# Shorter start and tail for the fused group-norm and quantised convolution kernel: split first load and last store, earlier first statistics, reordered scalar and Pool pipelines

A Trainium2 kernel in raw Bass, reviewed for correctness before it was run.

## The reference

~~~python
import numpy as np
import jax
import jax.numpy as jnp
def _softmax(x, axis=-1):
    return jax.nn.softmax(x, axis=axis)
def _gelu(x):
    return jax.nn.gelu(x, approximate=True)
def _silu(x):
    return jax.nn.silu(x)
def _sigmoid(x):
    return jax.nn.sigmoid(x)
def _layernorm(x, axis=-1, eps=1e-05):
    m = jnp.mean(x, axis=axis, keepdims=True)
    v = jnp.var(x, axis=axis, keepdims=True)
    return (x - m) / jnp.sqrt(v + eps)
def _scatter_add(tgt, idx, src, axis=0):
    return tgt.at[idx].add(src)
def _segment_sum(src, seg, n):
    return jax.ops.segment_sum(src, seg, n)
kernel_name = 'mk_conv_preact_d1_conv_nchw1024_r2_cbe761'
def setup_inputs(seed: int=0):
    np.random.seed(seed)
    _w = jnp.asarray
    def _rec_inputs():
        import jax
        import jax.numpy as jnp
        _gk = jax.random.key(seed)
        x = -8.268e-05 + 0.9999 * jax.random.normal(jax.random.fold_in(_gk, 1), (32, 512, 28, 28), jnp.float32)
        return x
    x = _rec_inputs()
    def _L0_conv_setup():
        import jax, jax.numpy as jnp
        import numpy as np
        GROUPS = 4
        WEIGHT_LEVELS = 16
        ACT_LEVELS = 16
        BN_EPS = 1e-05
        def ste_round(v):
            return v + jax.lax.stop_gradient(jnp.round(v) - v)
        key = jax.random.key(seed)
        k_x, k_w = jax.random.split(key)
        B, C, H, W = (32, 512, 28, 28)
        Cg = C // GROUPS
        x = jax.random.normal(k_x, (B, C, H, W), dtype=jnp.float32)
        weight = jax.random.normal(k_w, (C, Cg), dtype=jnp.float32) * 0.05
        return {'x': x, 'weight': weight, 'lW': jnp.float32(-0.15), 'uW': jnp.float32(0.15), 'lA': jnp.float32(-2.0), 'uA': jnp.float32(2.0), 'gamma': jnp.ones((C,), jnp.float32), 'beta': jnp.zeros((C,), jnp.float32), 'running_mean': jnp.zeros((C,), jnp.float32), 'running_var': jnp.ones((C,), jnp.float32)}
    _L0_conv_all = _L0_conv_setup()
    _L0_conv_in = {k: v for k, v in _L0_conv_all.items() if k in ('weight', 'lW', 'uW', 'lA', 'uA', 'gamma', 'beta', 'running_mean', 'running_var')}
    del _L0_conv_all
    return {'x': x, 'L0_conv_weight': _L0_conv_in['weight'], 'L0_conv_lW': _L0_conv_in['lW'], 'L0_conv_uW': _L0_conv_in['uW'], 'L0_conv_lA': _L0_conv_in['lA'], 'L0_conv_uA': _L0_conv_in['uA'], 'L0_conv_gamma': _L0_conv_in['gamma'], 'L0_conv_beta': _L0_conv_in['beta'], 'L0_conv_running_mean': _L0_conv_in['running_mean'], 'L0_conv_running_var': _L0_conv_in['running_var']}
def reference(x, L0_conv_weight, L0_conv_lW, L0_conv_uW, L0_conv_lA, L0_conv_uA, L0_conv_gamma, L0_conv_beta, L0_conv_running_mean, L0_conv_running_var):
    import jax
    import jax.numpy as jnp
    def _L0_conv_ref(x, weight, lW, uW, lA, uA, gamma, beta, running_mean, running_var):
        import jax, jax.numpy as jnp
        import numpy as np
        GROUPS = 4
        WEIGHT_LEVELS = 16
        ACT_LEVELS = 16
        BN_EPS = 1e-05
        def ste_round(v):
            return v + jax.lax.stop_gradient(jnp.round(v) - v)
        B, C, H, W = x.shape
        G = GROUPS
        Cg = C // G
        identity = x
        perm = jnp.concatenate([jnp.arange(1, G), jnp.arange(1)])
        xg = x.reshape(B, G, Cg, H, W)[:, perm]
        xa = jnp.clip((xg - lA) / (uA - lA), 0.0, 1.0)
        xa = ste_round(xa * (ACT_LEVELS - 1)) / (ACT_LEVELS - 1)
        wq = jnp.clip((weight - lW) / (uW - lW), 0.0, 1.0)
        wq = ste_round(wq * (WEIGHT_LEVELS - 1)) / (WEIGHT_LEVELS - 1)
        wq = (wq - 0.5) * 2.0
        wg = wq.reshape(G, Cg, Cg)
        y = jnp.einsum('bgihw,goi->bgohw', xa, wg).reshape(B, C, H, W)
        inv = gamma / jnp.sqrt(running_var + BN_EPS)
        y = y * inv[None, :, None, None] + (beta - running_mean * inv)[None, :, None, None]
        y = jax.nn.relu(y)
        return y + identity
    def _gn(v, G=32, eps=1e-05):
        B_, C_, H_, W_ = v.shape
        g = v.reshape(B_, G, C_ // G, H_, W_)
        m = jnp.mean(g, axis=(2, 3, 4), keepdims=True)
        s = jnp.var(g, axis=(2, 3, 4), keepdims=True)
        return ((g - m) / jnp.sqrt(s + eps)).reshape(v.shape)
    def _ln_c(v, eps=1e-06):
        m = jnp.mean(v, axis=1, keepdims=True)
        s = jnp.var(v, axis=1, keepdims=True)
        return (v - m) / jnp.sqrt(s + eps)
    def _ln_t(v, eps=1e-05):
        m = jnp.mean(v, axis=-1, keepdims=True)
        s = jnp.var(v, axis=-1, keepdims=True)
        return (v - m) / jnp.sqrt(s + eps)
    def _to_tokens(v):
        B_, C_, H_, W_ = v.shape
        return v.reshape(B_, C_, H_ * W_).transpose(0, 2, 1)
    def _from_tokens(t, like):
        B_, C_, H_, W_ = like.shape
        return t.transpose(0, 2, 1).reshape(B_, C_, H_, W_)
    x = x + _L0_conv_ref(_gn(x), L0_conv_weight, L0_conv_lW, L0_conv_uW, L0_conv_lA, L0_conv_uA, L0_conv_gamma, L0_conv_beta, L0_conv_running_mean, L0_conv_running_var)
    return x
_drawn_inputs = setup_inputs
def setup_inputs(seed=0):
    import zlib
    import numpy as np
    out = dict(_drawn_inputs(seed))
    spreads = {'L0_conv_gamma': (1.0, 0.2),
     'L0_conv_beta': (0.0, 0.28),
     'L0_conv_running_mean': (0.0, 0.271),
     'L0_conv_running_var': (1.0, 0.2)}
    factors = {}
    for name, (base, spread) in spreads.items():
        noise = np.random.default_rng([zlib.crc32(name.encode()), seed]).standard_normal(out[name].shape)
        drawn = base * np.exp(spread * noise) if base else spread * noise
        out[name] = jnp.asarray(drawn.astype(out[name].dtype))
    for name, factor in factors.items():
        out[name] = (out[name] * factor).astype(out[name].dtype)
    return out
~~~

## The kernel before

This version passed the check below.

~~~python
from contextlib import ExitStack
import concourse.bass as bass
from concourse import mybir
ALU = mybir.AluOpType
ACT = mybir.ActivationFunctionType
F32 = mybir.dt.float32
BF16 = mybir.dt.bfloat16
I16 = mybir.dt.int16
P = 128
CONV_GROUPS = 4
NORM_GROUPS = 32
NORM_EPS = 1e-5
BN_EPS = 1e-5
LEVELS = 16
TOP = float(LEVELS - 1)
RING = 4
PARTS = 3
Y_ON_POOL = 3
AHEAD = 2
DMA = 16
def fused_norm_quantised_conv(nc, x, weight, lW, uW, lA, uA, gamma, beta, running_mean, running_var, out):
    B, C, H, W = x.shape
    G = CONV_GROUPS
    HW = H * W
    HALF = HW // 2
    PER_NORM = C // NORM_GROUPS
    SUBSETS = 4
    COUNT = HW // SUBSETS
    PAIRS = PER_NORM * SUBSETS
    assert C == G * P and B % RING == 0 and HALF <= nc.vector.BN_STATS_FMAX and HALF % 2 == 0
    TRIPS = B // RING
    x_v = x.rearrange("(t j) (g p) h w -> t j p g (h w)", p=P, j=RING)
    out_v = out.rearrange("(t j) (g p) h w -> t j p g (h w)", p=P, j=RING)
    with ExitStack() as ctx:
        def sb(name, shape, dtype):
            return ctx.enter_context(nc.sbuf_tensor(name, shape, dtype))
        def ps(name, shape, dtype):
            return ctx.enter_context(nc.psum_tensor(name, shape, dtype))
        def sem(name):
            return ctx.enter_context(nc.semaphore(name))
        xs = sb("xs", [P, RING, G, HW], F32)
        ys = sb("ys", [P, RING, G, HW], F32)
        levels = sb("levels", [P, 2, G, HW], I16)
        codes = sb("codes", [P, 2, G, HW], BF16)
        stats = sb("stats", [P, 2, G, SUBSETS, 3], F32)
        pair_sums = sb("pair_sums", [P, G, 2, 3], F32)
        stat_sums = sb("stat_sums", [P, 2, G, 3], F32)
        gmean = sb("gmean", [P, 2, G], F32)
        dev = sb("dev", [P, G, SUBSETS], F32)
        dev2 = sb("dev2", [P, G, SUBSETS], F32)
        dev2_pairs = sb("dev2_pairs", [P, G, 2], F32)
        dev2_sum = sb("dev2_sum", [P, G], F32)
        std = sb("std", [P, 2, G], F32)
        half_var = sb("half_var", [P, 2, G], F32)
        rough = sb("rough", [P, 2, G], F32)
        newt = sb("newt", [P, 3, G], F32)
        three_halves = sb("three_halves", [P, G], F32)
        rstd = sb("rstd", [P, G], F32)
        mean_q = sb("mean_q", [P, G], F32)
        mean_rstd = sb("mean_rstd", [P, G], F32)
        q_scale = sb("q_scale", [P, 2, G], F32)
        q_bias = sb("q_bias", [P, 2, G], F32)
        y_scale = sb("y_scale", [P, 2, G], F32)
        y_bias = sb("y_bias", [P, 2, G], F32)
        w_raw = sb("w_raw", [P, G, P], F32)
        w_lev = sb("w_lev", [P, G, P], I16)
        w_rest = sb("w_rest", [P, G, P], F32)
        w_t = sb("w_t", [P, PARTS, G, P], BF16)
        rows = sb("rows", [4 * G, P], F32)
        cols = sb("cols", [P, 4, G], F32)
        bounds = sb("bounds", [P, 4], F32)
        w_rng = sb("w_rng", [P, 3], F32)
        a_rng = sb("a_rng", [P, 4], F32)
        bn = sb("bn", [P, 8, G], F32)
        bias_bn = sb("bias_bn", [P, G], F32)
        floor = sb("floor", [P, G], F32)
        eps = sb("eps", [P, 3], F32)
        ident = sb("ident", [P, P], F32)
        avg = sb("avg", [P, P], F32)
        avg_n = sb("avg_n", [P, P], F32)
        prod = ps("prod", [P, 2, 2, 512], F32)
        mean_ps = ps("mean_ps", [P, 512], F32)
        var_ps = ps("var_ps", [P, 512], F32)
        prep_ps = ps("prep_ps", [P, G, P], F32)
        cols_ps = ps("cols_ps", [P, 512], F32)
        x_loaded = [sem(f"x_loaded{j}") for j in range(RING)]
        stored = [sem(f"stored{j}") for j in range(RING)]
        params_in = sem("params_in")
        weights_in = sem("weights_in")
        consts_done = sem("consts_done")
        eps_done = sem("eps_done")
        cols_done = sem("cols_done")
        bn_std_done = sem("bn_std_done")
        bn_var_in = sem("bn_var_in")
        w_scaled = sem("w_scaled")
        w_turned = sem("w_turned")
        w_ready = sem("w_ready")
        params_ready = sem("params_ready")
        prep_step = sem("prep_step")
        consts_step = sem("consts_step")
        stats_done = sem("stats_done")
        stats_summed = sem("stats_summed")
        mean_summed = sem("mean_summed")
        mean_ready = sem("mean_ready")
        dev_ready = sem("dev_ready")
        var_summed = sem("var_summed")
        std_ready = sem("std_ready")
        rough_ready = sem("rough_ready")
        q_ready = sem("q_ready")
        coef_ready = sem("coef_ready")
        coef_step = sem("coef_step")
        quantised = sem("quantised")
        capped = sem("capped")
        y_ready = sem("y_ready")
        y_rest = sem("y_rest")
        multiplied = sem("multiplied")
        final = sem("final")
        def over_images(engine, image):
            for j in range(RING):
                image(0, j)
            with engine.Fori(1, TRIPS - 1) as t:
                for j in range(RING):
                    image(t, j)
            for j in range(RING):
                image(TRIPS - 1, j)
        def later(t, j, by):
            return t + (j + by) // RING, (j + by) % RING
        def inside(t, j, by=0):
            return not isinstance(t, int) or 0 <= RING * t + j + by < B
        block = ctx.enter_context(nc.Block())
        @block.sync
        def _(sync):
            sync.dma_start(xs[:, 0], x_v[0, 0]).then_inc(x_loaded[0], DMA)
            sync.dma_start(w_raw[:], weight.rearrange("(g o) i -> o g i", o=P)).then_inc(weights_in, DMA)
            def load(t, j):
                if inside(t, j, -RING):
                    n = RING * t + j
                    sync.wait_ge(y_rest, n - RING + 1)
                    sync.wait_ge(y_ready, Y_ON_POOL * (n - RING) + Y_ON_POOL)
                sync.dma_start(xs[:, j], x_v[t, j]).then_inc(x_loaded[j], DMA)
            def store(t, j):
                sync.wait_ge(final, G * (RING * t + j) + G)
                sync.dma_start(out_v[t, j], ys[:, j]).then_inc(stored[j], DMA)
            sync.wait_ge(params_in, 8 * DMA)
            for j in range(1, RING):
                load(0, j)
            with sync.Fori(0, TRIPS - 1) as t:
                for j in range(RING):
                    load(t + 1, j)
                    store(t, j)
            for j in range(RING):
                store(TRIPS - 1, j)
            for j in range(RING):
                sync.wait_ge(stored[j], DMA * TRIPS)
        @block.scalar
        def _(act):
            for k, scalar in enumerate((lW, uW, lA, uA)):
                act.dma_start(bounds[:, k:k + 1], scalar.to_broadcast([P, 1])).then_inc(params_in, DMA)
            for k, vec in enumerate((gamma, beta, running_mean, running_var)):
                act.dma_start(rows[k * G:k * G + G, :], vec.rearrange("(g p) -> g p", p=P)).then_inc(params_in, DMA)
            act.wait_ge(eps_done, 1)
            act.wait_ge(bn_var_in, 1)
            nc.scalar.activation(bn[:, 0], cols[:, 3], ACT.Sqrt, bias=eps[:, 1:2]).then_inc(bn_std_done, 1)
            def image(t, j):
                n, par = RING * t + j, j % 2
                act.wait_ge(mean_summed, n + 1)
                nc.scalar.activation(gmean[:, par], mean_ps[:, 0:G], ACT.Identity).then_inc(mean_ready, 1)
                act.wait_ge(var_summed, n + 1)
                nc.scalar.activation(half_var[:, par], var_ps[:, 0:G], ACT.Identity, bias=eps[:, 2:3], scale=0.5)
                nc.scalar.activation(std[:, par], var_ps[:, 0:G], ACT.Sqrt, bias=eps[:, 0:1]).then_inc(std_ready, 1)
                act.wait_ge(q_ready, n + 1)
                if inside(t, j, -2):
                    act.wait_ge(capped, 2 * (n - 2) + 2)
                for g in range(G):
                    src = (g + 1) % G
                    nc.scalar.activation(levels[:, par, g], xs[:, j, src], ACT.Relu,
                                         bias=q_bias[:, par, src:src + 1],
                                         scale=q_scale[:, par, src:src + 1]).then_inc(quantised, 1)
                act.wait_ge(coef_ready, n + 1)
                if inside(t, j, -RING):
                    act.wait_ge(stored[j], DMA * t)
                for g in range(Y_ON_POOL, G):
                    done = nc.scalar.activation(ys[:, j, g], xs[:, j, g], ACT.Identity, bias=y_bias[:, par, g:g + 1],
                                                scale=y_scale[:, par, g:g + 1])
                done.then_inc(y_rest, 1)
            over_images(act, image)
        @block.gpsimd
        def _(pool):
            step = [0]
            def chained(ins):
                step[0] += 1
                ins.then_inc(consts_step, 1)
                pool.wait_ge(consts_step, step[0])
            nc.gpsimd.memset(eps[:, 0:1], NORM_EPS)
            nc.gpsimd.memset(eps[:, 2:3], 0.5 * NORM_EPS)
            nc.gpsimd.memset(three_halves[:], 1.5)
            nc.gpsimd.memset(eps[:, 1:2], BN_EPS).then_inc(eps_done, 1)
            nc.gpsimd.memset(ident[:], 0.0)
            chained(nc.gpsimd.memset(avg[:], 1.0 / PAIRS))
            nc.gpsimd.affine_select(out=ident[:], in_=ident[:], compare_op=ALU.not_equal, fill=1.0, base=0,
                                    pattern=[[-1, P]], channel_multiplier=1)
            blocks = avg[:].rearrange("p (b c) -> p b c", c=PER_NORM)
            chained(nc.gpsimd.affine_select(out=blocks, in_=blocks, compare_op=ALU.is_ge, fill=0.0, base=0,
                                            pattern=[[-PER_NORM, P // PER_NORM], [0, PER_NORM]], channel_multiplier=1))
            chained(nc.gpsimd.affine_select(out=blocks, in_=blocks, compare_op=ALU.is_ge, fill=0.0, base=PER_NORM - 1,
                                            pattern=[[PER_NORM, P // PER_NORM], [0, PER_NORM]], channel_multiplier=-1))
            nc.gpsimd.tensor_scalar(avg_n[:], avg[:], 1.0 / COUNT, None, ALU.mult).then_inc(consts_done, 1)
            pool.wait_ge(params_ready, 1)
            LINKS = 11
            def linked(t, j, k, ins):
                ins.then_inc(coef_step, 1)
                pool.wait_ge(coef_step, LINKS * (RING * t + j) + k)
            def sum_subsets(t, j):
                par = j % 2
                pool.wait_ge(stats_done, RING * t + j + 1)
                linked(t, j, 1, nc.gpsimd.tensor_tensor(pair_sums[:], stats[:, par, :, 0:2], stats[:, par, :, 2:4],
                                                        ALU.add))
                nc.gpsimd.tensor_tensor(stat_sums[:, par], pair_sums[:, :, 0], pair_sums[:, :, 1],
                                        ALU.add).then_inc(stats_summed, 1)
            def deviations(t, j):
                par = j % 2
                pool.wait_ge(mean_ready, RING * t + j + 1)
                linked(t, j, 2, nc.gpsimd.tensor_tensor(dev[:], stats[:, par, :, :, 1],
                                                        gmean[:, par].unsqueeze(2).to_broadcast([P, G, SUBSETS]),
                                                        ALU.subtract))
                linked(t, j, 3, nc.gpsimd.tensor_tensor(dev2[:], dev[:], dev[:], ALU.mult))
                linked(t, j, 4, nc.gpsimd.tensor_tensor(dev2_pairs[:], dev2[:, :, 0:2], dev2[:, :, 2:4], ALU.add))
                nc.gpsimd.tensor_tensor(dev2_sum[:], dev2_pairs[:, :, 0], dev2_pairs[:, :, 1],
                                        ALU.add).then_inc(dev_ready, 1)
            def coefficients(t, j):
                par = j % 2
                pool.wait_ge(rough_ready, RING * t + j + 1)
                linked(t, j, 5, nc.gpsimd.tensor_tensor(newt[:, 0], rough[:, par], rough[:, par], ALU.mult))
                linked(t, j, 6, nc.gpsimd.tensor_tensor(newt[:, 1], newt[:, 0], half_var[:, par], ALU.mult))
                linked(t, j, 7, nc.gpsimd.tensor_tensor(newt[:, 2], three_halves[:], newt[:, 1], ALU.subtract))
                linked(t, j, 8, nc.gpsimd.tensor_tensor(rstd[:], newt[:, 2], rough[:, par], ALU.mult))
                linked(t, j, 9, nc.gpsimd.tensor_tensor(q_scale[:, par], rstd[:], a_rng[:, 2:3].to_broadcast([P, G]),
                                                        ALU.mult))
                linked(t, j, 10, nc.gpsimd.tensor_tensor(mean_q[:], gmean[:, par], q_scale[:, par], ALU.mult))
                nc.gpsimd.tensor_tensor(q_bias[:, par], a_rng[:, 3:4].to_broadcast([P, G]), mean_q[:],
                                        ALU.subtract).then_inc(q_ready, 1)
                linked(t, j, 11, nc.gpsimd.tensor_tensor(mean_rstd[:], gmean[:, par], rstd[:], ALU.mult))
                nc.gpsimd.tensor_tensor(y_bias[:, par], bias_bn[:], mean_rstd[:], ALU.subtract)
                nc.gpsimd.tensor_scalar(y_scale[:, par], rstd[:], 1.0, None, ALU.add).then_inc(coef_ready, 1)
            def affine(t, j, g):
                par = j % 2
                nc.gpsimd.tensor_scalar(ys[:, j, g], xs[:, j, g], y_scale[:, par, g:g + 1], y_bias[:, par, g:g + 1],
                                        ALU.mult, ALU.add).then_inc(y_ready, 1)
            sum_subsets(0, 0)
            deviations(0, 0)
            coefficients(0, 0)
            def image(t, j):
                more = inside(t, j, 1)
                pool.wait_ge(coef_ready, RING * t + j + 1)
                if inside(t, j, -RING):
                    pool.wait_ge(stored[j], DMA * t)
                if more:
                    sum_subsets(*later(t, j, 1))
                    deviations(*later(t, j, 1))
                affine(t, j, 0)
                affine(t, j, 1)
                if more:
                    coefficients(*later(t, j, 1))
                for g in range(2, Y_ON_POOL):
                    affine(t, j, g)
            over_images(pool, image)
        @block.vector
        def _(dve):
            step = [0]
            def chained(ins):
                step[0] += 1
                ins.then_inc(prep_step, 1)
                dve.wait_ge(prep_step, step[0])
            dve.wait_ge(params_in, 8 * DMA)
            nc.vector.tensor_tensor(w_rng[:, 0:1], bounds[:, 1:2], bounds[:, 0:1], ALU.subtract)
            chained(nc.vector.tensor_tensor(a_rng[:, 0:1], bounds[:, 3:4], bounds[:, 2:3], ALU.subtract))
            nc.vector.reciprocal(w_rng[:, 1:2], w_rng[:, 0:1])
            chained(nc.vector.reciprocal(a_rng[:, 1:2], a_rng[:, 0:1]))
            nc.vector.tensor_scalar(a_rng[:, 2:3], a_rng[:, 1:2], TOP, None, ALU.mult)
            nc.vector.tensor_scalar(a_rng[:, 3:4], a_rng[:, 1:2], bounds[:, 2:3], -TOP, ALU.mult, ALU.mult)
            dve.wait_ge(weights_in, DMA)
            chained(nc.vector.tensor_scalar(w_rest[:], w_raw[:], bounds[:, 0:1], w_rng[:, 1:2], ALU.subtract, ALU.mult))
            chained(nc.vector.tensor_scalar(w_rest[:], w_rest[:], 0.0, 1.0, ALU.max, ALU.min))
            chained(nc.vector.tensor_scalar(w_lev[:], w_rest[:], TOP, None, ALU.mult))
            nc.vector.tensor_scalar(w_rest[:], w_lev[:], 2.0, -TOP, ALU.mult, ALU.add)
            dve.wait_ge(cols_done, 1)
            nc.vector.tensor_copy(cols[:], cols_ps[:, 0:4 * G]).then_inc(bn_var_in, 1)
            dve.wait_ge(bn_std_done, 1)
            nc.vector.reciprocal(bn[:, 1], bn[:, 0])
            chained(nc.vector.tensor_scalar(bn[:, 2], cols[:, 3], eps[:, 1:2], None, ALU.add))
            chained(nc.vector.tensor_tensor(bn[:, 3], bn[:, 1], bn[:, 1], ALU.mult))
            chained(nc.vector.tensor_tensor(bn[:, 3], bn[:, 3], bn[:, 2], ALU.mult))
            chained(nc.vector.tensor_scalar(bn[:, 3], bn[:, 3], -0.5, 1.5, ALU.mult, ALU.add))
            chained(nc.vector.tensor_tensor(bn[:, 4], bn[:, 3], bn[:, 1], ALU.mult))
            chained(nc.vector.tensor_tensor(bn[:, 5], bn[:, 4], cols[:, 0], ALU.mult))
            nc.vector.tensor_scalar(bn[:, 6], bn[:, 5], 1.0 / (TOP * TOP), None, ALU.mult)
            chained(nc.vector.tensor_tensor(bn[:, 7], bn[:, 5], cols[:, 2], ALU.mult))
            nc.vector.tensor_tensor(floor[:], bn[:, 7], cols[:, 1], ALU.subtract)
            nc.vector.tensor_tensor(bias_bn[:], cols[:, 1], bn[:, 7], ALU.subtract).then_inc(params_ready, 1)
            for g in range(G):
                scaled = nc.vector.tensor_scalar(w_raw[:, g], w_rest[:, g], bn[:, 6, g:g + 1], None, ALU.mult)
            scaled.then_inc(w_scaled, 1)
            def weight_parts():
                dve.wait_ge(w_turned, 1)
                chained(nc.vector.tensor_copy(w_t[:, 0], prep_ps[:]))
                chained(nc.vector.tensor_tensor(w_rest[:], prep_ps[:], w_t[:, 0], ALU.subtract))
                chained(nc.vector.tensor_copy(w_t[:, 1], w_rest[:]))
                nc.vector.tensor_tensor(w_t[:, 2], w_rest[:], w_t[:, 1], ALU.subtract).then_inc(w_ready, 1)
            def image_stats(t, j, g):
                if g == 0:
                    dve.wait_ge(x_loaded[j], DMA * t + DMA)
                for h in range(2):
                    two = stats[:, j % 2, g, 2 * h:2 * h + 2].rearrange("p s k -> p (s k)")
                    done = nc.vector.bn_stats(two, xs[:, j, g, h * HALF:(h + 1) * HALF])
                if g == G - 1:
                    done.then_inc(stats_done, 1)
            def rough_rstd(t, j):
                dve.wait_ge(std_ready, RING * t + j + 1)
                nc.vector.reciprocal(rough[:, j % 2], std[:, j % 2]).then_inc(rough_ready, 1)
            def cap(t, j, half):
                two = slice(half * G // 2, (half + 1) * G // 2)
                dve.wait_ge(quantised, G * (RING * t + j) + (half + 1) * G // 2)
                nc.vector.tensor_scalar(codes[:, j % 2, two], levels[:, j % 2, two], TOP, None, ALU.min).then_inc(capped, 1)
            def finish(t, j, g):
                n = RING * t + j
                if g < Y_ON_POOL:
                    dve.wait_ge(y_ready, Y_ON_POOL * n + g + 1)
                else:
                    dve.wait_ge(y_rest, n + 1)
                dve.wait_ge(multiplied, G * n + g + 1)
                two = ys[:, j, g].rearrange("p (h f) -> p h f", h=2)
                nc.vector.scalar_tensor_tensor(out=two, in0=prod[:, g % 2, :, 0:HALF], scalar=floor[:, g:g + 1],
                                               in1=two, op0=ALU.max, op1=ALU.add).then_inc(final, 1)
            for g in range(G):
                image_stats(0, 0, g)
            weight_parts()
            rough_rstd(0, 0)
            for g in range(G):
                image_stats(0, 1, g)
            def image(t, j):
                more = inside(t, j, AHEAD)
                cap(t, j, 0)
                if more:
                    image_stats(*later(t, j, AHEAD), 0)
                cap(t, j, 1)
                if more:
                    image_stats(*later(t, j, AHEAD), 1)
                finish(t, j, 0)
                if inside(t, j, 1):
                    rough_rstd(*later(t, j, 1))
                for g in range(1, G):
                    if more and g + 1 < G:
                        image_stats(*later(t, j, AHEAD), g + 1)
                    finish(t, j, g)
            over_images(dve, image)
        @block.tensor
        def _(pe):
            pe.wait_ge(consts_done, 1)
            pe.wait_ge(params_in, 8 * DMA)
            nc.tensor.transpose(cols_ps[:, 0:4 * G], rows[:], ident[0:4 * G, 0:4 * G]).then_inc(cols_done, 1)
            pe.wait_ge(w_scaled, 1)
            for g in range(G):
                turned = nc.tensor.transpose(prep_ps[:, g], w_raw[:, g], ident[:])
            turned.then_inc(w_turned, 1)
            def average_stats(t, j):
                pe.wait_ge(stats_summed, RING * t + j + 1)
                nc.tensor.matmul(mean_ps[:, 0:G], avg[:], stat_sums[:, j % 2, :, 1], start=True,
                                 stop=True).then_inc(mean_summed, 1)
                nc.tensor.matmul(var_ps[:, 0:G], avg_n[:], stat_sums[:, j % 2, :, 2], start=True, stop=False)
            def average_deviations(t, j):
                pe.wait_ge(dev_ready, RING * t + j + 1)
                nc.tensor.matmul(var_ps[:, 0:G], avg[:], dev2_sum[:], start=False, stop=True).then_inc(var_summed, 1)
            def multiply(t, j, g):
                n = RING * t + j
                if g % 2 == 0:
                    pe.wait_ge(capped, 2 * n + g // 2 + 1)
                if inside(t, j, -1) or g >= 2:
                    pe.wait_ge(final, G * n + g - 1)
                for part in range(PARTS):
                    for h in range(2):
                        done = nc.tensor.matmul(prod[:, g % 2, h, 0:HALF], w_t[:, part, g],
                                                codes[:, j % 2, g, h * HALF:(h + 1) * HALF],
                                                start=(part == 0), stop=(part == PARTS - 1))
                done.then_inc(multiplied, 1)
            average_stats(0, 0)
            average_deviations(0, 0)
            pe.wait_ge(w_ready, 1)
            def image(t, j):
                more = inside(t, j, 1)
                if more:
                    average_stats(*later(t, j, 1))
                multiply(t, j, 0)
                if more:
                    average_deviations(*later(t, j, 1))
                for g in range(1, G):
                    multiply(t, j, g)
            over_images(pe, image)
_INS = ["x", "L0_conv_weight", "L0_conv_lW", "L0_conv_uW", "L0_conv_lA", "L0_conv_uA", "L0_conv_gamma",
        "L0_conv_beta", "L0_conv_running_mean", "L0_conv_running_var"]
def kernel(**inputs):
    import numpy as np
    import concourse.bacc as bacc
    from concourse.bass_utils import run_bass_kernel_spmd
    nc = bacc.Bacc("TRN2", target_bir_lowering=False, num_devices=1)
    arrays, args = {}, []
    for name in _INS:
        a = np.ascontiguousarray(inputs[name])
        if a.size == 1:
            a = a.reshape(1, 1)
        arrays[f"in_{name}"] = a
        args.append(nc.dram_tensor(f"in_{name}", a.shape, mybir.dt.from_np(a.dtype), kind="ExternalInput").ap())
    shape = arrays["in_x"].shape
    args.append(nc.dram_tensor("out", shape, F32, kind="ExternalOutput").ap())
    fused_norm_quantised_conv(nc, *args)
    result = run_bass_kernel_spmd(nc, [arrays], core_ids=[0])
    return result.results[0]["out"]
~~~

## The change

The change shortens the start and the end of the pipeline. Image 0 is loaded in four group slices, each with its own semaphore, so its statistics can start early and run ahead of the weight preparation. The last image is stored group by group. ScalarE now prepares the next image's quantised levels inside the current image. Pool works one image at a time, its coefficient chain is cut to ten links, and a single `coef_ready` replaces `q_ready`.

~~~diff
--- before.py
+++ after.py
@@ -74,16 +74,18 @@
         bn = sb("bn", [P, 8, G], F32)
         bias_bn = sb("bias_bn", [P, G], F32)
         floor = sb("floor", [P, G], F32)
         eps = sb("eps", [P, 3], F32)
+        early = sb("early", [P, 1], F32)
         ident = sb("ident", [P, P], F32)
         avg = sb("avg", [P, P], F32)
         avg_n = sb("avg_n", [P, P], F32)
         prod = ps("prod", [P, 2, 2, 512], F32)
         mean_ps = ps("mean_ps", [P, 512], F32)
         var_ps = ps("var_ps", [P, 512], F32)
         prep_ps = ps("prep_ps", [P, G, P], F32)
         cols_ps = ps("cols_ps", [P, 512], F32)
+        first_loaded = [sem(f"first_loaded{g}") for g in range(G)]
         x_loaded = [sem(f"x_loaded{j}") for j in range(RING)]
         stored = [sem(f"stored{j}") for j in range(RING)]
         params_in = sem("params_in")
         weights_in = sem("weights_in")
@@ -105,9 +107,8 @@
         dev_ready = sem("dev_ready")
         var_summed = sem("var_summed")
         std_ready = sem("std_ready")
         rough_ready = sem("rough_ready")
-        q_ready = sem("q_ready")
         coef_ready = sem("coef_ready")
         coef_step = sem("coef_step")
         quantised = sem("quantised")
         capped = sem("capped")
@@ -129,9 +130,10 @@
             return not isinstance(t, int) or 0 <= RING * t + j + by < B
         block = ctx.enter_context(nc.Block())
         @block.sync
         def _(sync):
-            sync.dma_start(xs[:, 0], x_v[0, 0]).then_inc(x_loaded[0], DMA)
+            for g in range(G):
+                sync.dma_start(xs[:, 0, g], x_v[0, 0][:, g]).then_inc(first_loaded[g], DMA)
             sync.dma_start(w_raw[:], weight.rearrange("(g o) i -> o g i", o=P)).then_inc(weights_in, DMA)
             def load(t, j):
                 if inside(t, j, -RING):
                     n = RING * t + j
@@ -140,50 +142,68 @@
                 sync.dma_start(xs[:, j], x_v[t, j]).then_inc(x_loaded[j], DMA)
             def store(t, j):
                 sync.wait_ge(final, G * (RING * t + j) + G)
                 sync.dma_start(out_v[t, j], ys[:, j]).then_inc(stored[j], DMA)
-            sync.wait_ge(params_in, 8 * DMA)
             for j in range(1, RING):
                 load(0, j)
             with sync.Fori(0, TRIPS - 1) as t:
                 for j in range(RING):
                     load(t + 1, j)
                     store(t, j)
+            for j in range(RING - 1):
+                store(TRIPS - 1, j)
+            for g in range(G):
+                sync.wait_ge(final, G * (B - 1) + g + 1)
+                sync.dma_start(out_v[TRIPS - 1, RING - 1][:, g], ys[:, RING - 1, g]).then_inc(stored[RING - 1], DMA)
             for j in range(RING):
-                store(TRIPS - 1, j)
-            for j in range(RING):
-                sync.wait_ge(stored[j], DMA * TRIPS)
+                sync.wait_ge(stored[j], DMA * (TRIPS + (G - 1 if j == RING - 1 else 0)))
         @block.scalar
         def _(act):
             for k, scalar in enumerate((lW, uW, lA, uA)):
                 act.dma_start(bounds[:, k:k + 1], scalar.to_broadcast([P, 1])).then_inc(params_in, DMA)
             for k, vec in enumerate((gamma, beta, running_mean, running_var)):
                 act.dma_start(rows[k * G:k * G + G, :], vec.rearrange("(g p) -> g p", p=P)).then_inc(params_in, DMA)
             act.wait_ge(eps_done, 1)
+            nc.scalar.activation(early[:], eps[:, 0:1], ACT.Sqrt, bias=eps[:, 1:2])
             act.wait_ge(bn_var_in, 1)
             nc.scalar.activation(bn[:, 0], cols[:, 3], ACT.Sqrt, bias=eps[:, 1:2]).then_inc(bn_std_done, 1)
-            def image(t, j):
-                n, par = RING * t + j, j % 2
-                act.wait_ge(mean_summed, n + 1)
-                nc.scalar.activation(gmean[:, par], mean_ps[:, 0:G], ACT.Identity).then_inc(mean_ready, 1)
-                act.wait_ge(var_summed, n + 1)
+            def copy_mean(t, j):
+                act.wait_ge(mean_summed, RING * t + j + 1)
+                nc.scalar.activation(gmean[:, j % 2], mean_ps[:, 0:G], ACT.Identity).then_inc(mean_ready, 1)
+            def deviation(t, j):
+                par = j % 2
+                act.wait_ge(var_summed, RING * t + j + 1)
                 nc.scalar.activation(half_var[:, par], var_ps[:, 0:G], ACT.Identity, bias=eps[:, 2:3], scale=0.5)
                 nc.scalar.activation(std[:, par], var_ps[:, 0:G], ACT.Sqrt, bias=eps[:, 0:1]).then_inc(std_ready, 1)
-                act.wait_ge(q_ready, n + 1)
+            def quantise(t, j):
+                n, par = RING * t + j, j % 2
+                act.wait_ge(coef_ready, n + 1)
                 if inside(t, j, -2):
                     act.wait_ge(capped, 2 * (n - 2) + 2)
                 for g in range(G):
                     src = (g + 1) % G
                     nc.scalar.activation(levels[:, par, g], xs[:, j, src], ACT.Relu,
                                          bias=q_bias[:, par, src:src + 1],
                                          scale=q_scale[:, par, src:src + 1]).then_inc(quantised, 1)
-                act.wait_ge(coef_ready, n + 1)
+            def affine_rest(t, j):
+                par = j % 2
                 if inside(t, j, -RING):
                     act.wait_ge(stored[j], DMA * t)
                 for g in range(Y_ON_POOL, G):
                     done = nc.scalar.activation(ys[:, j, g], xs[:, j, g], ACT.Identity, bias=y_bias[:, par, g:g + 1],
                                                 scale=y_scale[:, par, g:g + 1])
                 done.then_inc(y_rest, 1)
+            copy_mean(0, 0)
+            deviation(0, 0)
+            quantise(0, 0)
+            def image(t, j):
+                more = inside(t, j, 1)
+                if more:
+                    copy_mean(*later(t, j, 1))
+                affine_rest(t, j)
+                if more:
+                    deviation(*later(t, j, 1))
+                    quantise(*later(t, j, 1))
             over_images(act, image)
         @block.gpsimd
         def _(pool):
             step = [0]
@@ -205,9 +225,9 @@
             chained(nc.gpsimd.affine_select(out=blocks, in_=blocks, compare_op=ALU.is_ge, fill=0.0, base=PER_NORM - 1,
                                             pattern=[[PER_NORM, P // PER_NORM], [0, PER_NORM]], channel_multiplier=-1))
             nc.gpsimd.tensor_scalar(avg_n[:], avg[:], 1.0 / COUNT, None, ALU.mult).then_inc(consts_done, 1)
             pool.wait_ge(params_ready, 1)
-            LINKS = 11
+            LINKS = 10
             def linked(t, j, k, ins):
                 ins.then_inc(coef_step, 1)
                 pool.wait_ge(coef_step, LINKS * (RING * t + j) + k)
             def sum_subsets(t, j):
@@ -233,36 +253,26 @@
                 linked(t, j, 5, nc.gpsimd.tensor_tensor(newt[:, 0], rough[:, par], rough[:, par], ALU.mult))
                 linked(t, j, 6, nc.gpsimd.tensor_tensor(newt[:, 1], newt[:, 0], half_var[:, par], ALU.mult))
                 linked(t, j, 7, nc.gpsimd.tensor_tensor(newt[:, 2], three_halves[:], newt[:, 1], ALU.subtract))
                 linked(t, j, 8, nc.gpsimd.tensor_tensor(rstd[:], newt[:, 2], rough[:, par], ALU.mult))
-                linked(t, j, 9, nc.gpsimd.tensor_tensor(q_scale[:, par], rstd[:], a_rng[:, 2:3].to_broadcast([P, G]),
-                                                        ALU.mult))
-                linked(t, j, 10, nc.gpsimd.tensor_tensor(mean_q[:], gmean[:, par], q_scale[:, par], ALU.mult))
+                nc.gpsimd.tensor_tensor(q_scale[:, par], rstd[:], a_rng[:, 2:3].to_broadcast([P, G]), ALU.mult)
+                linked(t, j, 9, nc.gpsimd.tensor_tensor(mean_rstd[:], gmean[:, par], rstd[:], ALU.mult))
+                nc.gpsimd.tensor_tensor(mean_q[:], gmean[:, par], q_scale[:, par], ALU.mult)
+                nc.gpsimd.tensor_scalar(y_scale[:, par], rstd[:], 1.0, None, ALU.add)
+                linked(t, j, 10, nc.gpsimd.tensor_tensor(y_bias[:, par], bias_bn[:], mean_rstd[:], ALU.subtract))
+                if inside(t, j, -RING):
+                    pool.wait_ge(stored[j], DMA * t)
                 nc.gpsimd.tensor_tensor(q_bias[:, par], a_rng[:, 3:4].to_broadcast([P, G]), mean_q[:],
-                                        ALU.subtract).then_inc(q_ready, 1)
-                linked(t, j, 11, nc.gpsimd.tensor_tensor(mean_rstd[:], gmean[:, par], rstd[:], ALU.mult))
-                nc.gpsimd.tensor_tensor(y_bias[:, par], bias_bn[:], mean_rstd[:], ALU.subtract)
-                nc.gpsimd.tensor_scalar(y_scale[:, par], rstd[:], 1.0, None, ALU.add).then_inc(coef_ready, 1)
+                                        ALU.subtract).then_inc(coef_ready, 1)
             def affine(t, j, g):
                 par = j % 2
                 nc.gpsimd.tensor_scalar(ys[:, j, g], xs[:, j, g], y_scale[:, par, g:g + 1], y_bias[:, par, g:g + 1],
                                         ALU.mult, ALU.add).then_inc(y_ready, 1)
-            sum_subsets(0, 0)
-            deviations(0, 0)
-            coefficients(0, 0)
             def image(t, j):
-                more = inside(t, j, 1)
-                pool.wait_ge(coef_ready, RING * t + j + 1)
-                if inside(t, j, -RING):
-                    pool.wait_ge(stored[j], DMA * t)
-                if more:
-                    sum_subsets(*later(t, j, 1))
-                    deviations(*later(t, j, 1))
-                affine(t, j, 0)
-                affine(t, j, 1)
-                if more:
-                    coefficients(*later(t, j, 1))
-                for g in range(2, Y_ON_POOL):
+                sum_subsets(t, j)
+                deviations(t, j)
+                coefficients(t, j)
+                for g in range(Y_ON_POOL):
                     affine(t, j, g)
             over_images(pool, image)
         @block.vector
         def _(dve):
@@ -270,15 +280,30 @@
             def chained(ins):
                 step[0] += 1
                 ins.then_inc(prep_step, 1)
                 dve.wait_ge(prep_step, step[0])
+            def image_stats(t, j, g):
+                if isinstance(t, int) and (t, j) == (0, 0):
+                    dve.wait_ge(first_loaded[g], DMA)
+                elif g == 0:
+                    dve.wait_ge(x_loaded[j], DMA * t + (DMA if j else 0))
+                for h in range(2):
+                    two = stats[:, j % 2, g, 2 * h:2 * h + 2].rearrange("p s k -> p (s k)")
+                    done = nc.vector.bn_stats(two, xs[:, j, g, h * HALF:(h + 1) * HALF])
+                if g == G - 1:
+                    done.then_inc(stats_done, 1)
+            def rough_rstd(t, j):
+                dve.wait_ge(std_ready, RING * t + j + 1)
+                nc.vector.reciprocal(rough[:, j % 2], std[:, j % 2]).then_inc(rough_ready, 1)
             dve.wait_ge(params_in, 8 * DMA)
             nc.vector.tensor_tensor(w_rng[:, 0:1], bounds[:, 1:2], bounds[:, 0:1], ALU.subtract)
             chained(nc.vector.tensor_tensor(a_rng[:, 0:1], bounds[:, 3:4], bounds[:, 2:3], ALU.subtract))
             nc.vector.reciprocal(w_rng[:, 1:2], w_rng[:, 0:1])
             chained(nc.vector.reciprocal(a_rng[:, 1:2], a_rng[:, 0:1]))
             nc.vector.tensor_scalar(a_rng[:, 2:3], a_rng[:, 1:2], TOP, None, ALU.mult)
             nc.vector.tensor_scalar(a_rng[:, 3:4], a_rng[:, 1:2], bounds[:, 2:3], -TOP, ALU.mult, ALU.mult)
+            for g in range(G):
+                image_stats(0, 0, g)
             dve.wait_ge(weights_in, DMA)
             chained(nc.vector.tensor_scalar(w_rest[:], w_raw[:], bounds[:, 0:1], w_rng[:, 1:2], ALU.subtract, ALU.mult))
             chained(nc.vector.tensor_scalar(w_rest[:], w_rest[:], 0.0, 1.0, ALU.max, ALU.min))
             chained(nc.vector.tensor_scalar(w_lev[:], w_rest[:], TOP, None, ALU.mult))
@@ -296,8 +321,9 @@
             nc.vector.tensor_scalar(bn[:, 6], bn[:, 5], 1.0 / (TOP * TOP), None, ALU.mult)
             chained(nc.vector.tensor_tensor(bn[:, 7], bn[:, 5], cols[:, 2], ALU.mult))
             nc.vector.tensor_tensor(floor[:], bn[:, 7], cols[:, 1], ALU.subtract)
             nc.vector.tensor_tensor(bias_bn[:], cols[:, 1], bn[:, 7], ALU.subtract).then_inc(params_ready, 1)
+            rough_rstd(0, 0)
             for g in range(G):
                 scaled = nc.vector.tensor_scalar(w_raw[:, g], w_rest[:, g], bn[:, 6, g:g + 1], None, ALU.mult)
             scaled.then_inc(w_scaled, 1)
             def weight_parts():
@@ -305,19 +331,8 @@
                 chained(nc.vector.tensor_copy(w_t[:, 0], prep_ps[:]))
                 chained(nc.vector.tensor_tensor(w_rest[:], prep_ps[:], w_t[:, 0], ALU.subtract))
                 chained(nc.vector.tensor_copy(w_t[:, 1], w_rest[:]))
                 nc.vector.tensor_tensor(w_t[:, 2], w_rest[:], w_t[:, 1], ALU.subtract).then_inc(w_ready, 1)
-            def image_stats(t, j, g):
-                if g == 0:
-                    dve.wait_ge(x_loaded[j], DMA * t + DMA)
-                for h in range(2):
-                    two = stats[:, j % 2, g, 2 * h:2 * h + 2].rearrange("p s k -> p (s k)")
-                    done = nc.vector.bn_stats(two, xs[:, j, g, h * HALF:(h + 1) * HALF])
-                if g == G - 1:
-                    done.then_inc(stats_done, 1)
-            def rough_rstd(t, j):
-                dve.wait_ge(std_ready, RING * t + j + 1)
-                nc.vector.reciprocal(rough[:, j % 2], std[:, j % 2]).then_inc(rough_ready, 1)
             def cap(t, j, half):
                 two = slice(half * G // 2, (half + 1) * G // 2)
                 dve.wait_ge(quantised, G * (RING * t + j) + (half + 1) * G // 2)
                 nc.vector.tensor_scalar(codes[:, j % 2, two], levels[:, j % 2, two], TOP, None, ALU.min).then_inc(capped, 1)
@@ -330,12 +345,9 @@
                 dve.wait_ge(multiplied, G * n + g + 1)
                 two = ys[:, j, g].rearrange("p (h f) -> p h f", h=2)
                 nc.vector.scalar_tensor_tensor(out=two, in0=prod[:, g % 2, :, 0:HALF], scalar=floor[:, g:g + 1],
                                                in1=two, op0=ALU.max, op1=ALU.add).then_inc(final, 1)
-            for g in range(G):
-                image_stats(0, 0, g)
             weight_parts()
-            rough_rstd(0, 0)
             for g in range(G):
                 image_stats(0, 1, g)
             def image(t, j):
                 more = inside(t, j, AHEAD)
@@ -357,20 +369,22 @@
         def _(pe):
             pe.wait_ge(consts_done, 1)
             pe.wait_ge(params_in, 8 * DMA)
             nc.tensor.transpose(cols_ps[:, 0:4 * G], rows[:], ident[0:4 * G, 0:4 * G]).then_inc(cols_done, 1)
-            pe.wait_ge(w_scaled, 1)
-            for g in range(G):
-                turned = nc.tensor.transpose(prep_ps[:, g], w_raw[:, g], ident[:])
-            turned.then_inc(w_turned, 1)
             def average_stats(t, j):
                 pe.wait_ge(stats_summed, RING * t + j + 1)
                 nc.tensor.matmul(mean_ps[:, 0:G], avg[:], stat_sums[:, j % 2, :, 1], start=True,
                                  stop=True).then_inc(mean_summed, 1)
                 nc.tensor.matmul(var_ps[:, 0:G], avg_n[:], stat_sums[:, j % 2, :, 2], start=True, stop=False)
             def average_deviations(t, j):
                 pe.wait_ge(dev_ready, RING * t + j + 1)
                 nc.tensor.matmul(var_ps[:, 0:G], avg[:], dev2_sum[:], start=False, stop=True).then_inc(var_summed, 1)
+            average_stats(0, 0)
+            average_deviations(0, 0)
+            pe.wait_ge(w_scaled, 1)
+            for g in range(G):
+                turned = nc.tensor.transpose(prep_ps[:, g], w_raw[:, g], ident[:])
+            turned.then_inc(w_turned, 1)
             def multiply(t, j, g):
                 n = RING * t + j
                 if g % 2 == 0:
                     pe.wait_ge(capped, 2 * n + g // 2 + 1)
@@ -381,10 +395,8 @@
                         done = nc.tensor.matmul(prod[:, g % 2, h, 0:HALF], w_t[:, part, g],
                                                 codes[:, j % 2, g, h * HALF:(h + 1) * HALF],
                                                 start=(part == 0), stop=(part == PARTS - 1))
                 done.then_inc(multiplied, 1)
-            average_stats(0, 0)
-            average_deviations(0, 0)
             pe.wait_ge(w_ready, 1)
             def image(t, j):
                 more = inside(t, j, 1)
                 if more:
~~~

## The check

The check is the build for the chip, then a run in the instruction-level simulator with its race detector on. The run must end, and the outputs must be finite and agree with the reference within bounds. The ways it can end:

A. it passes
B. a data race: two accesses to the same memory (SBUF, PSUM or DRAM) that nothing orders, a PSUM bank conflict among them
C. a semaphore race: a wait that different increments can meet, or an increment or clear that is not ordered with a wait and can change what the wait sees
D. deadlock or hang: instructions wait on each other for ever, whether the build finds the cycle, the simulator stops, or the run times out
E. NaN or inf turns up in an output or on the way
F. wrong values: finite, but they differ from the reference by more than the check allows
G. a read of memory that was never written or still holds another tile's data, or an access out of bounds
H. the build refuses the kernel: no space, an operand or instruction that the hardware rules do not allow, or a check of the builder such as low-precision accumulation
I. the chip stops the program with an error

## The review, before the run

**Start-up order (deadlock).**
- DVE runs `image_stats(0, 0, g)` on `first_loaded[g]`, then weight levels, batch-norm columns and `params_ready`, then `rough_rstd(0, 0)`.
- That last wait needs `std_ready` ← `var_summed` ← `dev_ready` ← `mean_ready` ← `mean_summed` ← `stats_summed`. Pool needs only `params_ready` and `stats_done`, both already given.
- PE runs `average_stats(0, 0)` and `average_deviations(0, 0)` before `pe.wait_ge(w_scaled, 1)`, so DVE blocked in `rough_rstd` cannot block PE.
- ACT passes `bn_var_in` before `copy_mean(0, 0)`. No cycle.

**Steady state.**
- ACT in image n runs `copy_mean(n+1)`, `affine_rest(n)`, `deviation(n+1)`, `quantise(n+1)`.
- `copy_mean(n+1)` needs PE past `multiply(n-1, 3)`, so `final` ≥ 4n-2, which is `finish(n-1, 1)`. It also needs Pool past `affine(n, 2)` and `stats_done` ≥ n+2, given in DVE's image n-1. None needs `affine_rest(n)`.
- Pool's `stored[j]` wait in `coefficients` concerns image n-4, whose `finish` precedes `rough_rstd(n)`.

**Pool chain.**
- Links 1 to 10 are issued in order, matching `LINKS = 10`.
- `q_scale` is unlinked, but link 9 is waited for before `mean_q` reads it.
- `mean_q` and `y_scale` precede link 10, which is waited for before `q_bias` and `affine`. The removed `coef_ready` self-wait is therefore covered.
- The page "GPSIMD Engine Reference" of the Trainium skill requires a semaphore wait where one Pool instruction reads what another core wrote. These links supply it. The old kernel also let a later instruction's wait cover an earlier one.

**Buffers used again.**
- `q_scale`, `q_bias`, `y_scale`, `y_bias` (two slots): `coefficients(n+2)` waits for `rough_ready`, which follows ACT's `deviation(n+2)`. That comes after `quantise(n)` and `affine_rest(n)` in ACT order. Safe.
- `gmean`, `half_var`, `std`, `rough`: each rewrite for n+2 follows `sum_subsets(n+2)`, which follows `coefficients(n)`. Safe.
- `stats`: `image_stats(n+2)` follows `cap(n, 0)` ← `quantised` ← `coef_ready`, after Pool's reads. Safe.
- `levels`: the `capped` wait 2(n-2)+2 is kept. `codes` is unchanged.
- `xs`: a reload waits for `y_rest` and `y_ready` of n-4. `quantise(n-4)` is earlier on ACT.
- `ys`: Pool and ACT both wait for `stored[j]`. Each final slice waits for `G * (B - 1) + g + 1`.
- `mean_ps` and `var_ps`: PE rewrites only after `stats_summed` for n+1. Pool gives that after `mean_ready` and `rough_ready` for n, so ACT has read both. PSUM is exactly 8 banks with one purpose each.

**Counts.**
- `x_loaded[0]` loses image 0's increment, and its wait becomes `DMA * t`: 16 at t=1, 112 at t=7. The other slots keep `DMA * t + DMA`.
- `stored[3]` receives seven whole stores and four slices: 16·11 = 176 = `DMA * (TRIPS + 3)`.
- `image_stats` tests `isinstance(t, int)`, so a loop variable always takes the `x_loaded` path.

**Least trusted place.** ACT's `act.wait_ge(stored[j], DMA * t)` for image 31 waits for 112 on `stored[3]`. Slices 0 to 2 may add to that semaphore without being ordered after this wait, since only `finish(31, 3)` needs `y_rest`.

The page "DMA: Bandwidth & Descriptors" of the Trainium skill warns that in-flight DMAs sharing a semaphore can fill each other's count. Here all seven whole stores land before any slice is issued, because Pool waits for 112 before `coef_ready` and `y_ready`. ACT has itself passed that `coef_ready` in `quantise`. The four slices overlap only each other, and only the full 176 is waited for. The wait has one meaning; only a coarse detector would object.

**Rest.** `early` reads `eps` after `eps_done` and is never read. Dropping Sync's `params_in` wait removes no dependency. The slices `x_v[0, 0][:, g]` and `xs[:, 0, g]` are both [P, HW]. The arithmetic is unchanged, and `early` is the only new buffer, at [P, 1].

Chances: A 0.80, B 0.05, C 0.08, D 0.03, E 0.005, F 0.015, G 0.01, H 0.01, I 0.00.

Forecast: A

## The result

The version passed the check.

## An earlier try

An earlier version of this change failed with a data race:

~~~text
RaceCondition: Single-core race (core 0)
WRITE(bn) without proper synchronization with prior op WRITE(bn) which is Activation instruction #9, but this WRITE is only synchronized with Activation instructions through #0.
Prior Instruction I-200 : ACT Activation wait:S[eps_done]>=1 out=[dt.float32@bn_set:[[32, 128], [1, 1]]] in=[dt.float32@eps_set:[[3, 128], [1, 1]], dt.float32@eps_set+1:[[3, 128], [1, 1]], 1, 0] func=ActivationFunctionType.Sqrt 
Current Instruction I-202 : ACT Activation wait:S[bn_var_in]>=1 out=[dt.float32@bn_set:[[32, 128], [1, 4]]] in=[dt.float32@cols_set+12:[[16, 128], [1, 4]], dt.float32@eps_set+1:[[3, 128], [1, 1]], 1, 0] func=ActivationFunctionType.Sqrt  update:S[bn_std_done]++1
~~~

From that version to this one:

~~~diff
--- before.py
+++ after.py
@@ -75,6 +75,7 @@
         bias_bn = sb("bias_bn", [P, G], F32)
         floor = sb("floor", [P, G], F32)
         eps = sb("eps", [P, 3], F32)
+        early = sb("early", [P, 1], F32)
         ident = sb("ident", [P, P], F32)
         avg = sb("avg", [P, P], F32)
         avg_n = sb("avg_n", [P, P], F32)
@@ -162,7 +163,7 @@
             for k, vec in enumerate((gamma, beta, running_mean, running_var)):
                 act.dma_start(rows[k * G:k * G + G, :], vec.rearrange("(g p) -> g p", p=P)).then_inc(params_in, DMA)
             act.wait_ge(eps_done, 1)
-            nc.scalar.activation(bn[:, 0, 0:1], eps[:, 0:1], ACT.Sqrt, bias=eps[:, 1:2])
+            nc.scalar.activation(early[:], eps[:, 0:1], ACT.Sqrt, bias=eps[:, 1:2])
             act.wait_ge(bn_var_in, 1)
             nc.scalar.activation(bn[:, 0], cols[:, 3], ACT.Sqrt, bias=eps[:, 1:2]).then_inc(bn_std_done, 1)
             def copy_mean(t, j):
~~~

## Which parts matter

Each of these was run through the same check:

- the change without its part at lines 133 to 154 (from `sync.dma_start(xs[:, 0], x_v[0, 0]).then_inc(x_loaded[0], DMA)`) of the kernel before: deadlocked ("DeadlockException: Deadlock detected! / simulate(): machine quiescent with 49 timeline(s) still parked — deadlock: /   core 0 I-1395: parked on DeviceAcquire { device: Engine { engine: PE, component: WAIT_STAGE }, role: OTHER, parts: DeviceParts { mask: 65535, mode: 0 } }")

## Why

**What the pass covers.** The run ended, the race detector stayed silent and the values agreed. Which line carries which hazard is shown by a run in two places only. The rest is read from the code.

**The early Sqrt on ScalarE.** The earlier try wrote `bn[:, 0, 0:1]` with an activation that had no increment. The next activation wrote `bn[:, 0]`, which overlaps it in one column. Its wait, `act.wait_ge(bn_var_in, 1)`, is fed by VectorE, which had never waited for the first activation. The tool reported "WRITE(bn) without proper synchronization with prior op WRITE(bn)". Being on one engine was not accepted as order. The passing version writes `early[:]`, which no other instruction touches. The printed difference between the two versions is only that buffer and that destination, so these runs decide the point.

**First load and its semaphores.** Sync raises `first_loaded[g]` once per group slice, and VectorE waits `dve.wait_ge(first_loaded[g], DMA)`. `stats_done` for image 0 follows all four waits, so ScalarE, which first reads `xs[:, 0]` behind its `coef_ready` wait, and Pool, whose affines stand behind its `stats_done` wait, are ordered behind all four slices.

With the Sync part put back to the old form, nothing raises `first_loaded`. In code order, VectorE's `image_stats(0, 0, g)` stands before the copy that gives `bn_var_in` and before `params_ready`. Pool stands at `params_ready`, ScalarE at `bn_var_in`, PE at `average_stats(0, 0)`. All wait on VectorE, directly or through Pool, and VectorE waits for an increment that nothing makes. The run deadlocked. The printed excerpt names a PE wait stage only, so VectorE as the root is read from the code.

**Slot 0 counts.** `x_loaded[0]` no longer counts image 0, so its wait is `DMA * t + (DMA if j else 0)`: 16 at t = 1, 112 at t = 7. Keeping `DMA * t + DMA` for slot 0 would ask for 32 where 16 is due, and the second load waits on work behind that wait. That slip was not run.

**Start-up order.** On VectorE, `rough_rstd(0, 0)` stands before `scaled.then_inc(w_scaled, 1)`. On PE, `average_stats(0, 0)` and `average_deviations(0, 0)` now stand before `pe.wait_ge(w_scaled, 1)`. Had PE kept the transposes first, PE would wait for `w_scaled` while VectorE waited for `std_ready`, which needs PE's averages. That would be a deadlock; not run.

**Pool's shorter chain.** `mean_q` reads `q_scale`, issued before link 9, and Pool has waited for link 9 by then. `q_bias` reads `mean_q`, and the affines read `y_scale` and `y_bias`; all three were issued no later than link 10, which is waited for. Leaving `LINKS = 11` with ten increments per image would make image 1's first link wait for 12 after only 11. That would hang; not run.

**Last store.** `final` is waited for at 125, 126, 127 and 128. `stored[3]` gets seven whole stores and four slices, 11 × 16 = 176, which the last wait asks for. Pool passes `stored[3]` ≥ 112 before image 31's `coef_ready`, so every whole store counted on `stored[3]` has landed before a slice can be issued. The deadlocked run had the old tail and never reached it, so it shows nothing about the new one.

**Not settled.** The new ScalarE order, the Pool chain and the tail were not run apart. Neither was the removed `params_in` wait on Sync.

## On a chip

The pass says nothing of the time saved at start and end, which is the purpose of the change; no timing is shown. The page "ScalarE: Activation LUTs" of the Trainium skill calls for measuring Sqrt where accuracy matters, and the kernel refines its result with a Newton step, but nothing shown compares those values with a chip.

## The review in hindsight

The forecast of A was right. Among the steps that support it are the tracing of start-up in code order, "PE runs `average_stats(0, 0)` and `average_deviations(0, 0)` before `pe.wait_ge(w_scaled, 1)`", together with the counts 112 and 176. The reversal run fits its reading that VectorE starts on `first_loaded[g]`.

The place it trusted least, `stored[3]` in the last trip, drew no complaint. Its argument there, that Pool's 112 precedes image 31's `coef_ready` and so every slice, still stands.

One real gap: "`early` reads `eps` after `eps_done` and is never read" closes the read side only. The hazard an earlier try met there was a second write by the same engine. Asking who else writes the destination would have closed it fully: `early` has a single writer, and the following Sqrt writes `bn[:, 0]`.

## What to carry to other kernels

When a warm-up instruction is added, give its output a buffer that nothing else writes or reads. The race detector refused two overlapping ScalarE writes although both ran on one engine in program order.

When a load is split over new semaphores, change the issuing side and every waiting side together and recount the old semaphore. Restoring one side alone deadlocked here.

When slices and whole transfers share a semaphore, check that all earlier transfers have landed before the first slice is issued, since DMAs in flight on one semaphore can fill each other's count.
